# A change to a kernel

A Trainium2 kernel in raw Bass. Each change is traced through the code before it is run; then its result is given, and at the end why.

## The inputs

The reference program's inputs, by name, type and shape:

~~~text
L0_attn_hidden_states: float32 [8, 256, 512]
L0_attn_qkv_w: float32 [12288, 512]
L0_attn_out_w: float32 [512, 4096]
L0_attn_gate_w: float32 [4096, 512]
L0_attn_norm_w: float32 [4096]
L0_ffn_router_w: float32 [512, 16]
L0_ffn_router_b: float32 [16]
L0_ffn_router_bias: float32 [16]
L0_ffn_ew1: float32 [16, 512, 128]
L0_ffn_eb1: float32 [16, 128]
L0_ffn_ew2: float32 [16, 512, 128]
L0_ffn_eb2: float32 [16, 128]
L0_ffn_ew3: float32 [16, 128, 512]
L0_ffn_eb3: float32 [16, 512]
L0_ffn_sw1: float32 [512, 256]
L0_ffn_sb1: float32 [256]
L0_ffn_sw2: float32 [512, 256]
L0_ffn_sb2: float32 [256]
L0_ffn_sw3: float32 [256, 512]
L0_ffn_sb3: float32 [512]
L1_attn_Wqkv: float32 [512, 384]
L1_attn_bqkv: float32 [384]
L1_attn_Wo: float32 [128, 512]
L1_attn_bo: float32 [512]
L1_ffn_A: float32 [64, 16, 512]
L1_ffn_B: float32 [64, 512, 16]
L1_ffn_Wr: float32 [64, 512]
~~~

## The kernel

This version passes the check below. Parts that the changes do not touch are left out, as marked.

~~~python
import math
from contextlib import ExitStack
import numpy as np
import concourse.bass as bass
from concourse import mybir
F32 = mybir.dt.float32
F32R = mybir.dt.float32r
I32 = mybir.dt.int32
ALU = mybir.AluOpType
ACT = mybir.ActivationFunctionType
AX_X = mybir.AxisListType.X
P = 128
B, S, D = 8, 256, 512
T = B * S
NT = T // P
KC = D // P
GT = 512
NG = T // GT
TPG = GT // P
EPS = 1e-5
H, DH = 32, 128
# ... lines 22 to 25 left out
OCOLS = 2 * D
MC = S + P
# ... lines 28 to 54 left out
    def __init__(self, eng, sem, n=0):
        self.eng, self.sem, self.n = eng, sem, n
# ... lines 57 to 67 left out
def three_passes(pe, out, parts, start, stop):
    n = len(parts)
    for i, (wh, wl, mh, ml) in enumerate(parts):
        pe.matmul(out, wh, mh, start=start and i == 0, stop=False, skip_group_check=True)
        pe.matmul(out, wh, ml, start=False, stop=False, skip_group_check=True)
        ins = pe.matmul(out, wl, mh, start=False, stop=stop and i == n - 1, skip_group_check=True)
    return ins
# ... lines 75 to 105 left out
        self.lg, self.sc, self.m0, self.m1 = (
            work[:, i * n:(i + 1) * n].rearrange("p (t e) -> p t e", e=E) for i in range(4))
# ... lines 108 to 123 left out
        first = self.weight[:, 0:n].unsqueeze(1).to_broadcast(full)
# ... lines 125 to 129 left out
    def scores(self, v):
        over_e = [P, NT, E]
        self.chain = c = Chain(v, self.v_side)
        v.wait_ge(self.dma_side, 32)
        c.link(v.tensor_tensor(self.lg, self.logits, self.b.unsqueeze(1).to_broadcast(over_e), ALU.add))
        c.link(v.tensor_reduce(self.red, self.lg, AX_X, ALU.max))
        v.tensor_tensor(self.lg, self.lg, self.red.unsqueeze(2).to_broadcast(over_e),
                        ALU.subtract).then_inc(self.v_shift, 1)
        c.link(v.tensor_scalar(self.weight, self.consts[:, C_TILE:C_TILE + E], -1.0, float(E), ALU.mult, ALU.add))
# ... lines 139 to 249 left out
WBLK = 2 * P
WSEC = 7 * WBLK
RAW = 2 * SEC
HT = T // 2
HTILES = HT // P
# ... lines 255 to 273 stand in the diff
    def __init__(self, kind, m=0):
        self.kind, self.m = kind, m
        self.front, self.first, self.second, self.even, self.odd, self.end = (
            kind.startswith(k) for k in ("front", "first", "second", "even", "odd", "end"))
        self.n = UNITS if self.end else m * 2 + 1 if self.odd else m * 2 if self.even else int(self.second)
        self.u = self.n - 1
# ... lines 280 to 286 stand in the diff
            return 0
        if self.first:
            return first
        if self.second:
            return second
        if self.end:
            return third + both * ((UNITS - 2) // 2)
        return self.m * both + (third - both + (even if self.odd else 0))
    def last(self):
        return self.odd and isinstance(self.m, int) and self.m == UNITS // 2 - 1
    def split(self, what):
        return self.splits + self.SPLIT[self.kind][what]
    def summed(self, what):
        return self.sums + self.SUMMED[self.kind][what]
# ... lines 301 to 307 stand in the diff
        if self.even:
            return {"g": self.m * 2 + 1, "v0": self.m * 3 + 1, "v1": self.m * 3 + 2}.get(what, self.m * 2 + 2)
        if self.odd:
            return {"g": self.m * 3 + 2, "q": self.m * 3 + 3, "k": self.m * 2 + 3}[what]
        return 1 if self.front else 2 if self.first or what in ("g", "v") else 3
    def section(self, j):
        return j + (1 if self.odd else 0)
FRONT = [Round(f"front{h}") for h in range(2)]
FIRST, SECOND, END = (Round(k) for k in ("first", "second", "end"))
def zero(n):
    return isinstance(n, int) and n == 0
def attention(nc, ctx, x_tiles, xn_dram, x1_dram, token_slots, w_pairs, o_pairs, decay, norm_w, router_w,
# ... lines 320 to 322 left out
    def sb(name, shape, dt=F32):
        return ctx.enter_context(nc.sbuf_tensor(name, shape, dt))
    def sem(name):
        return ctx.enter_context(nc.semaphore(name))
    xh_at = -(-nc.sbuf_base // 32) * 32
    xh = sb("xh", [P, 8, 2, GT], F32R)
    xl_at = nc.sbuf_base
# ... lines 330 to 334 left out
    w_in = nc.alloc_sbuf_tensor_at("w_in", [P, 4 * WSEC], F32, offset=wl_at)
# ... lines 336 to 354 stand in the diff
    t5 = sb("t5", [P, GT])
    sq = sb("sq", [P, GT])
# ... lines 357 to 384 left out
    def pair_section(p, j):
        cols = w_pairs[p]
        if j == 2:
            return cols[:, 0:NSEC * SEC].rearrange("q (t r c) -> q t r c", t=2, r=3)[:, :, 2, :]
        return cols[:, NSEC * SEC:WCOLS] if j == "v" else cols[:, 3 * j * SEC:(3 * j + 2) * SEC]
# ... lines 390 to 449 left out
    class Normed:
        def __init__(self, m, buf):
            self.m = m
            self.stat = buf[:, 0:24].rearrange("p (t s) -> p t s", s=6)
            self.mv = buf[:, 24:32].rearrange("p (t s) -> p t s", s=2)
            self.var, self.root, self.rstd, self.shift = (buf[:, 32 + 4 * i:36 + 4 * i] for i in range(4))
        def statistics(self, v, tiles, first=0, arrived=None):
            c = Chain(v, ln_chain, 7 * self.m if self.m < 2 else 14 + 2 * (self.m - 2))
            for t in range(first, TPG):
                if arrived:
                    v.wait_ge(arrived[t], 16)
                ins = v.bn_stats(self.stat[:, t, :], tiles[t])
            c.link(ins)
            for t in range(TPG):
                ins = v.bn_aggr(self.mv[:, t, :], self.stat[:, t, :])
            c.link(ins)
            v.tensor_scalar(self.var, self.mv[:, :, 1], EPS, None, ALU.add).then_inc(ln_var, 1)
        def scale(self, v, tiles):
            c = Chain(v, ln_chain, 7 * self.m + 2 if self.m < 2 else 18 + 5 * (self.m - 2))
            rsqrt(v, ln_root, self.m + 1, c, self.var, self.root, self.rstd)
            for t in range(TPG):
                ins = v.tensor_scalar(tiles[t], tiles[t], self.mv[:, t, 0:1], self.rstd[:, t:t + 1],
                                      ALU.subtract, ALU.mult)
            ins.then_inc(ln_xn, 1)
        def scale_two(self, v, tiles):
            c = Chain(v, ln_chain, 7 * self.m + 2)
            rsqrt(v, ln_root, self.m + 1, c, self.var, self.root, self.rstd)
            v.scalar_tensor_tensor(self.shift, self.mv[:, :, 0], -1.0, self.rstd, ALU.mult, ALU.mult).then_inc(ln_shift, 1)
            for t in range(2):
                ins = v.tensor_scalar(tiles[t], tiles[t], self.mv[:, t, 0:1], self.rstd[:, t:t + 1],
                                      ALU.subtract, ALU.mult)
            ins.then_inc(ln_xn, 1)
        def scale_rest(self, a, tiles):
            a.wait_ge(ln_shift, self.m + 1)
            for t in range(2, TPG):
                ins = a.activation(tiles[t], tiles[t], ACT.Identity, bias=self.shift[:, t:t + 1],
                                   scale=self.rstd[:, t:t + 1])
            ins.then_inc(ln_xa, 1)
        def roots(self, a):
            a.wait_ge(ln_var, self.m + 1)
            a.activation(self.root, self.var, ACT.Sqrt).then_inc(ln_root, 1)
    with ExitStack() as inner:
        ps = [inner.enter_context(nc.psum_tensor(f"bank{i}", [P, GT], F32)) for i in range(8)]
        pj, sc, ot, op = ps[0:3], ps[3:5], ps[5], ps[6:8]
        x_pe_xt, x_a_xh, x_v_xl, x_sum, x_pe_rt, x_a_rt, x_pe_lg, x_v_lg = (
            sem(f"x_{n}") for n in ("pe_xt", "a_xh", "v_xl", "sum", "pe_rt", "a_rt", "pe_lg", "v_lg"))
        p_rw = sem("p_rw")
        ln_var, ln_root, ln_xn, ln_xa, ln_shift, ln_chain = (
            sem(f"ln_{n}") for n in ("var", "root", "xn", "xa", "shift", "chain"))
        dma_z = sem("dma_z")
# ... lines 500 to 506 stand in the diff
        gates = logits[:].rearrange("p (t e) -> p t e", e=E + 1)
        dma_w, dma_o, dma_d = [sem(f"dma_w{i}") for i in range(4)], sem("dma_o"), sem("dma_d")
# ... lines 509 to 514 stand in the diff
        p_comb, p_sq, x_fin, w_lo = (sem(n) for n in ("p_comb", "p_sq", "x_fin", "w_lo"))
        blocks = [Blocks(0, ps[3:8], [gT[:, 0, :], early_sums[0][:], gT[:, 1, :], early_sums[1][:]]),
                  Blocks(1, sc + [pj[0], pj[2]])]
        dma_rows = [sem(f"dma_rows{g}") for g in range(2)]
        def bring(sp, r, what, src):
            place = r.place(what)
            to = w_in[:, place * WSEC:place * WSEC + RAW]
            if what == "g":
                to = to.rearrange("q (t c) -> q t c", t=2)
            sp.dma_start(to, src).then_inc(dma_w[place], 16)
        def bring_values(sp, r, k):
            place = r.place(f"v{k}")
            for t in range(2):
                at = place * WSEC + t * 2 * WBLK
# ... lines 529 to 535 stand in the diff
            def sync(sp):
# ... lines 537 to 620 left out
        def half(h):
            last = h == 1
            def wait(eng, sem_, n):
                eng.wait_ge(sem_, n + h * TOTAL.get(sem_.name, 0))
            if last:
# ... lines 626 to 634 left out
                experts = routed_experts(nc, sem, xh_at, ps, *experts_in, w_at,
                                         lambda eng: wait(eng, pe_p, product_n(END, 1, 4)))
                layer1 = layer_one(nc, sem, xh_at, ps, *layer_one_in, experts["stored"], experts["late"])
# ... lines 638 to 644 stand in the diff
            ysh, ysl = ([[w[:, (2 + i) * WSEC + RAW:(2 + i) * WSEC + RAW + GT] for i in range(2)], [x[:] for x in y]]
# ... lines 646 to 659 left out
            def taken_n(r, what, j):
                if r.end:
                    return r.takes + ("ab", "t5", "a", "c").index(what) + 4 * j + 1
                if what == "v":
                    if r.first and j in early:
                        return (6 if last else 0) + j + 1
                    return r.takes + 19 + (j if r.first else V_ORDER.index(j))
                return r.takes + j * 6 + ("ab", "t5", "a", "e", "c", "b").index(what) + 1 + ahead(r, j)
# ... lines 668 to 678 left out
            def sync(sp):
                lead, rest = experts["sync"](sp) if last else (None, None)
                def run(r):
                    n = r.n
                    if r.end:
# ... lines 684 to 689 left out
                        else:
# ... lines 691 to 695 left out
                            for j in range(2):
                                wait(sp, pe_p, product_n(END, j, 4))
                                bring(sp, FRONT[1], "qk"[j], pair_section(0, j))
                        return
# ... lines 700 to 710 stand in the diff
                    wait(sp, pe_p, product_n(r, 0, 4))
                    if r.even:
                        bring_values(sp, r, 1)
                    elif r.last():
                        bring(sp, r, "q", shared_part(0))
                    else:
# ... lines 717 to 723 stand in the diff
                    elif r.last():
                        bring(sp, r, "k", shared_part(1))
                    else:
                        bring(sp, r, "k", pair_section(n + 1, 1))
# ... lines 728 to 738 stand in the diff
# ... lines 739 to 772 left out
            def tensor(pe):
# ... lines 774 to 829 left out
                def project_v(r, i):
# ... lines 831 to 841 left out
                    for s in range(2):
# ... lines 843 to 845 left out
                        for k in range(KC):
                            b = (k // 2) * 2 + t // TPG
                            c = slice(3 * WSEC + k * 2 * P, 3 * WSEC + (k + 1) * 2 * P)
# ... lines 849 to 879 stand in the diff
                    if t == 0:
                        wait(pe, w_lo, r.o_ready())
# ... lines 882 to 899 left out
                def section(r, j, *ks):
                    for k in ks:
                        product(r, j, k)
                def run(r):
                    if r.first:
# ... lines 905 to 924 left out
                        if last:
# ... lines 926 to 931 stand in the diff
                            wait(pe, v_masks, 1)
                            pe.matmul(ot[:, 0:NT * E], consts[:, C_TRI:C_TRI + P], masks, start=True, stop=True)
                            pe.matmul(op[0][:, 0:NT * E], consts[:, C_ONES:C_ONES + P], masks, start=True,
# ... lines 935 to 953 stand in the diff
# ... lines 954 to 966 left out
                        if r.end:
                            for t in range(TPG, HTILES):
                                if not last:
                                    for i in ((0, 1, 2, 3), (4, 5), (6, 7), ())[t - TPG]:
                                        if i % 4 == 0:
                                            wait(pe, dma_rows[i // 4], 16 * TPG)
                                        if i in (2, 3):
                                            wait(pe, a_c, taken_n(END, "ac"[i - 2], 1))
# ... lines 975 to 988 stand in the diff
                    if r.second:
                        for i in V_ORDER[:3]:
                            project_v(r, i)
# ... lines 992 to 999 stand in the diff
                        section(r, 4, *ORDER[2:])
                all_rounds(pe, run)
                wait(pe, p_sq, 4 * UNITS + 1)
# ... lines 1003 to 1005 left out
                if last:
                    pe.wait_ge(v_b3, 1)
                    pe.wait_ge(a_gt, NG)
# ... lines 1009 to 1015 stand in the diff
                    if t < 2:
                        wait(pe, v_acc, 8 * UNITS - 1 + t)
                    else:
                        wait(pe, v_fin, t - 1)
# ... lines 1020 to 1048 left out
            def scalar(a):
# ... lines 1050 to 1057 left out
                def take(r, j, what):
# ... lines 1059 to 1088 left out
                    src = {"a": pj[0], "c": pj[2], "b": pj[1], "e": t5}[what]
# ... lines 1090 to 1109 left out
                def split(r, what, *pieces):
                    for i in pieces:
                        cols = piece(r.place(what), i)
                        if i == 0 and what == "v":
                            wait(a, dma_w[3], 16 * r.arrived(what))
                        elif i == 0:
                            wait(a, p_comb, r.summed(what))
                        a.copy(wh[:, cols], w_in[:, cols]).then_inc(w_hi, 1)
                def split_o(n, i):
                    if i == 0:
# ... lines 1120 to 1125 stand in the diff
                    a.wait_ge(pe_gt, g + 1)
                    a.copy(gate_t[:, g * GT:(g + 1) * GT], sc[g % 2][0:GROWS, :]).then_inc(a_gt, 1)
                def run(r):
                    u = r.u
                    if r.first:
                        if not last:
# ... lines 1132 to 1142 left out
                            for i in range(12, 16):
                                blocks[0].high(a, i)
# ... lines 1145 to 1150 stand in the diff
                        blocks[h].take_route(a, 0, sc[0])
# ... lines 1152 to 1156 left out
                                norm.roots(a)
# ... lines 1158 to 1163 stand in the diff
                    if r.even:
# ... lines 1165 to 1167 left out
                    if r.end and last:
                        a.wait_ge(dma_b3, 48)
                        a.copy(b3s, b3_raw).then_inc(a_b3, 1)
# ... lines 1171 to 1179 stand in the diff
                        take_v(r, 1)
# ... lines 1181 to 1189 left out
                    if r.end and last:
                        split_o(UNITS, 0)
# ... lines 1192 to 1197 stand in the diff
                    elif r.second:
# ... lines 1199 to 1219 left out
                    if r.end:
                        wait(a, pe_p, product_n(r, 1, 4))
                        for i in range(2):
# ... lines 1223 to 1228 stand in the diff
                    if r.first:
# ... lines 1230 to 1242 left out
                    if r.first and last:
                        wait(a, x_fin, 0)
                    take(r, 2, "a")
# ... lines 1246 to 1256 stand in the diff
                            take_v(r, 2)
# ... lines 1258 to 1304 left out
                for what in "qk":
                    for i in range(4):
                        cols = piece(FRONT[1].place(what), i)
                        if i == 0:
                            a.wait_ge(p_comb, TOTAL["p_comb"] + FRONT[1].summed(what))
# ... lines 1310 to 1320 stand in the diff
                        wait(v, a_c, taken_n(r, "t5", j))
# ... lines 1322 to 1358 left out
                def shared_product(j, t):
# ... lines 1360 to 1363 left out
                    else:
                        wait(v, pe_p, product_n(END, j, 4))
                        src = pj[1]
# ... lines 1367 to 1374 left out
                def run(r):
                    n, u, first, second, end = r.n, r.u, r.first, r.second, r.end
                    if first:
# ... lines 1378 to 1397 left out
                            router.masks(v, v_masks)
# ... lines 1399 to 1428 stand in the diff
                                            ALU.subtract).then_inc(v_b3, 1)
# ... lines 1430 to 1448 left out
                        if end:
# ... lines 1450 to 1454 left out
                            for t in range(TPG, HTILES):
# ... lines 1456 to 1461 left out
                                if t == TPG + 1 and not last:
# ... lines 1463 to 1468 stand in the diff
                        add_out(u, 5)
                        add_out(u, 6)
                        summed(r, 2, "e")
                        add_out(u, 7)
# ... lines 1473 to 1480 stand in the diff
                all_rounds(v, run)
# ... lines 1482 to 1528 left out
            def gpsimd(pool):
# ... lines 1530 to 1533 left out
                def low(r, what, half=h):
                    pieces = 2 if what == "v" else 4
                    for i in range(pieces):
                        pool.wait_ge(w_hi, r.split(what) + (half * TOTAL["w_hi"] - pieces + i + 1))
                        cols = piece(r.place(what), i)
                        pool.tensor_tensor(wl[:, cols], w_in[:, cols], wh[:, cols].bitcast(F32), ALU.subtract).then_inc(
                            w_lo, 1)
# ... lines 1541 to 1551 stand in the diff
                    wait(pool, p_sq, 4 * u + g + 1)
                    c = slice((g // 2) * GT, (g // 2 + 1) * GT)
                    pool.tensor_tensor(sqacc[:, c], sqacc[:, c], sq[:], ALU.add).then_inc(p_sq, 1)
                def run(r):
                    n, u = r.n, r.u
                    if r.end and last:
# ... lines 1558 to 1563 stand in the diff
                        wait(pool, pe_s, 8 * UNITS)
                        pool.memset(wide, 0.0).then_inc(p_gx, 1)
                        pool.wait_ge(p_gx, 2)
                        pool.tensor_copy(wide.rearrange("p t (c e) -> p t c e", e=32)[:, :, :, 0:E + 1],
                                         gates.unsqueeze(2).to_broadcast([P, NT, 3, E + 1])).then_inc(p_gx, 1)
                        add_squares(u, 3)
                        return
# ... lines 1571 to 1578 stand in the diff
                        add_low(FRONT[1], "k", 1)
# ... lines 1580 to 1586 stand in the diff
                            pool.wait_ge(dma_ids, 16)
# ... lines 1588 to 1595 left out
                        send(0)
# ... lines 1597 to 1604 stand in the diff
                    if r.even:
# ... lines 1606 to 1623 left out
                    if r.second and last:
                        pool.wait_ge(v_slots, 1)
# ... lines 1626 to 1632 stand in the diff
                        sent(u)
# ... lines 1634 to 1696 left out
    end = at
    def sb(name, shape, dt=F32):
        nonlocal end
        t = nc.alloc_sbuf_tensor_at(name, shape, dt, offset=end)
        end += 4 * -(-math.prod(shape[1:]) // 8) * 8
        return t
    def pair(name, shape, dt=F32):
        return [sb(f"{name}{i}", shape, dt) for i in range(2)]
    def sem(name):
        return new_sem("e_" + name)
# ... lines 1707 to 1725 left out
    pe_xt, pe_h, pe_o, a_hi, a_hi3, a_xh, a_s, a_hh, a_y, v_lo, v_xl, v_hf, v_hl, v_y, p_lo3, p_cur, p_clear = (
        sem(n) for n in ("pe_xt", "pe_h", "pe_o", "a_hi", "a_hi3", "a_xh", "a_s", "a_hh", "a_y", "v_lo", "v_xl",
                         "v_hf", "v_hl", "v_y", "p_lo3", "p_cur", "p_clear"))
# ... lines 1729 to 1745 left out
    def wait(eng, sem_, n):
        if not isinstance(n, int) or n > 0:
            eng.wait_ge(sem_, n)
# ... lines 1749 to 1941 left out
    end = at
    def sb(name, shape, dt=F32):
        nonlocal end
        t = nc.alloc_sbuf_tensor_at(name, shape, dt, offset=end)
        end += 4 * -(-math.prod(shape[1:]) // 8) * 8
        return t
    def sem(name):
        return new_sem(name)
# ... lines 1950 to 1965 left out
    vt = sb("l1_v", [P, TPG, DH])
    mx = sb("l1_mx", [P, TPG])
    sm = sb("l1_sum", [P, TPG])
    oh = sb("l1_oh", [P, GT], F32R)
    ol = sb("l1_ol", [P, GT], F32R)
# ... lines 1971 to 2027 left out
    for what, g, i in events:
        if what in ("qkv", "part", "hid"):
# ... lines 2030 to 2032 left out
        if what not in ("qkv", "part", "hid") and what not in quiet:
# ... lines 2034 to 2059 left out
        for what, g, i in events:
# ... lines 2061 to 2156 left out
        for c, src in late_cols:
            a.copy(w1h[:, c], w1_late[:, src]).then_inc(a_late, 1)
        for what, g, i in events:
# ... lines 2160 to 2216 left out
        for k, (cols, src) in enumerate(late_cols):
# ... lines 2218 to 2220 left out
        for what, g, i in events:
# ... lines 2222 to 2350 left out
                        v.tensor_tensor(tile, ob[t][:], tile, ALU.add).then_inc(q["v_fin"], 1)
# ... lines 2352 to 2454 left out
~~~

## The check

Each version is built for the chip and then run in the instruction-level simulator with its race detector on. The run must end, and the outputs must be finite and agree with the reference within bounds. A version can fail by a data race, a semaphore race, a deadlock, NaN or inf, wrong values, a read of memory that it has not written, or a refusal by the build. The simulator fills memory that was never written with NaN and refuses most reads of bytes that still belong to an earlier tile. The race detector takes semaphore waits and drains, with what follows from them, as order. Queue order serves between TensorE's matmuls and transposes, except in the row-tile case below; on another engine it does not order a compute instruction's write after an earlier compute instruction's read, whatever the distance. It also counts as data races, when nothing orders them, two engines on one PSUM bank and 32-partition quadrant, reads included; two matmuls from different row tiles of one tiling mode into one bank and quadrant; and two Pool instructions in which different Q7 cores both read or both write the same 16 partitions, the cores being counted from each operand's start partition. A wait on an engine's compute instruction covers its earlier compute instructions. Most reads of SBUF or PSUM bytes last written under another tensor's name are refused, padding included.

## Change 1, to the kernel above

~~~diff
--- before.py
+++ after.py
@@ -255,19 +255,19 @@
 UNITS = NP_
 TOTAL = {"pe_p": 456, "pe_s": 128, "pe_av": 64, "pe_out": 136, "pe_sums": 1, "a_c": 388, "a_sq": 64,
          "a_yh": 68, "a_root2": 1, "w_hi": 294, "w_lo": 294, "v_c": 128, "v_mask": 128, "v_y": 64, "v_yl": 68, "v_acc": 128,
-         "v_sh": 4, "v_var2": 1, "v_fin": 8, "x_fin": 8, "v_nw": 16, "p_comb": 256, "p_sq": 65,
+         "v_sh": 4, "a_s": 256, "v_s": 256, "v_var2": 1, "v_fin": 8, "x_fin": 8, "v_nw": 16, "p_comb": 256, "p_sq": 65,
          "dma_w0": 16 * 24, "dma_w1": 16 * 17, "dma_w2": 16 * 16, "dma_w3": 16 * 23, "dma_o": 16 * 17, "dma_d": 256,
          "dma_again0": 64, "dma_again1": 64}
 ITEMS = ((0, 0), (0, 1), (1, 0), (1, 1), (0, 2), (0, 3), (1, 2), (1, 3))
 class Round:
     SPLIT = {"front0": {"v": 2, "q": 6, "k": 10, "g": 14}, "front1": {"q": 4, "k": 8, "v": 10, "g": 14},
-             "first": {"q": 4, "o": 6, "k": 10}, "second": {"g": 4, "v": 6, "q": 10, "k": 14, "o": 16},
-             "even": {"g": 4, "v0": 8, "v1": 12, "o": 14, "q": 18, "k": 22}, "odd": {"g": 4, "q": 8, "k": 12, "o": 14},
-             "end": {"o": 2}}
+             "first": {"q": 4, "k": 8}, "second": {"o": 2, "g": 6, "v": 8, "q": 12, "k": 16},
+             "even": {"g": 4, "o": 6, "v0": 10, "v1": 14, "q": 18, "k": 22}, "odd": {"o": 2, "g": 6, "q": 10, "k": 14},
+             "end": {"o": 2, "so": 4}}
     SUMMED = {"front0": {"q": 4, "k": 8, "g": 12}, "front1": {"q": 4, "k": 8, "g": 12}, "first": {"q": 4, "k": 8},
               "second": {"g": 4, "q": 8, "k": 12}, "even": {"g": 4, "v0": 8, "v1": 12, "q": 16, "k": 20},
               "odd": {"g": 4, "q": 8, "k": 12}}
-    READY = {"second": (-6, 0, 4, 6), "even": (-6, -2, 4, 12), "odd": (-4, 0, 4), "end": (-6, -2)}
+    READY = {"second": (-4, 0, 6, 8), "even": (-4, 0, 4, 14), "odd": (-4, 0, 6), "end": (-4, 0)}
     PLACE = {"front0": {"q": 0, "k": 1, "g": 2, "v": 3}, "front1": {"q": 0, "k": 1, "g": 2, "v": 3},
              "first": {"q": 0, "k": 1}, "second": {"g": 2, "v": 3, "q": 0, "k": 1},
              "even": {"g": 2, "v0": 3, "v1": 0, "q": 1, "k": 2}, "odd": {"g": 3, "q": 0, "k": 1}}
@@ -280,7 +280,7 @@
         self.products = self.since(0, 25, 50, 35, 56)
         self.takes = self.since(0, 22, 44, 30, 48)
         self.adds = self.since(0, 6, 12, 10, 16)
-        self.splits = self.since(14, 24, 40, 22, 36)
+        self.splits = self.since(14, 22, 38, 22, 36)
         self.sums = self.since(12, 20, 32, 20, 32)
     def since(self, first, second, third, even, both):
         if self.front:
@@ -301,7 +301,7 @@
     def ready(self, j):
         return self.splits + self.READY[self.kind][j]
     def o_ready(self):
-        return self.splits - (8 if self.odd else 4 if self.second else 0)
+        return self.split("o")
     def place(self, what):
         return self.PLACE[self.kind][what]
     def arrived(self, what):
@@ -336,19 +336,31 @@
     xl_s = nc.alloc_sbuf_tensor_at("xl_sums", [P, 4, 2, GT], F32R, offset=acc_at)
     hidden = [nc.alloc_sbuf_tensor_at(f"hidden{j}", [P, 2, GT], F32, offset=at + 4 * 3 * WSEC)
               for j, at in enumerate((w_at, wl_at))]
-    o_in = sb("o_in", [P, OCOLS])
+    qh, kh, vh = sb("qh", [P, 2, S], F32R), sb("kh", [P, 2, P], F32R), sb("vh", [P, 2, DH], F32R)
     oh_at = nc.sbuf_base
     oh = sb("oh", [P, OCOLS], F32R)
+    ol_at = nc.sbuf_base
     ol = sb("ol", [P, OCOLS], F32R)
+    o_in = nc.alloc_sbuf_tensor_at("o_in", [P, OCOLS], F32, offset=ol_at)
     qt_at = nc.sbuf_base
     qT = sb("qT", [P, 2, HT])
+    kt_at = nc.sbuf_base
     kT = sb("kT", [P, 2, HT])
     gT = sb("gT", [P, 2, HT])
+    vt_at = nc.sbuf_base
     vt = sb("vt", [P, HTILES, 2 * DH])
     vt_odd = [nc.alloc_sbuf_tensor_at(f"vt_odd{g}", [P, TPG, 2 * DH], F32, offset=at + 4 * 2 * GT)
               for g, at in enumerate((xh_at, xl_at))]
-    ms = [sb(f"ms{i}", [P, MC]) for i in range(2)]
-    dcur = sb("dcur", [P, 2, MC])
+    ms_at = nc.sbuf_base
+    ms = sb("ms", [P, 2, S])
+    ms2 = sb("ms2", [P, 2, P])
+    msh = sb("msh", [P, 2, S], F32R)
+    dcur = sb("dcur", [P, 2, S])
+    q_lo, k_lo = (nc.alloc_sbuf_tensor_at(n, [P, 2, HT], F32R, offset=at) for n, at in (("q_lo", qt_at), ("k_lo", kt_at)))
+    v_lo = nc.alloc_sbuf_tensor_at("v_lo", [P, HTILES, 2 * DH], F32R, offset=vt_at)
+    v_odd_lo = [nc.alloc_sbuf_tensor_at(f"v_odd_lo{g}", [P, TPG, 2 * DH], F32R, offset=at + 4 * 2 * GT)
+                for g, at in enumerate((xh_at, xl_at))]
+    ms_lo = nc.alloc_sbuf_tensor_at("ms_lo", [P, 2, S], F32R, offset=ms_at)
     yf = sb("yf", [P, GT])
     yh = [sb(f"yh{i}", [P, GT], F32R) for i in range(2)]
     yl = [sb(f"yl{i}", [P, GT], F32R) for i in range(2)]
@@ -500,7 +512,7 @@
         dma_xn = sem("dma_xn")
         dma_x1 = sem("dma_x1_rows")
         s_later = [sem(f"dma_x{g}") for g in (2, 3)]
-        later = [Normed(g, ms[0][:, (g - 2) * 64:(g - 1) * 64]) for g in (2, 3)]
+        later = [Normed(g, ms[:, 0, (g - 2) * 64:(g - 1) * 64]) for g in (2, 3)]
         side = far[:, 2 * D:4 * D]
         consts, rrows = side[:, 0:C_ALL], side[:, C_ALL:C_ALL + 2 * E]
         small = side[:, C_ALL + 2 * E:C_ALL + 2 * E + 2 * NT * GROUPS + NT + E]
@@ -509,6 +521,7 @@
         dma_x = [sem(f"dma_again{i}") for i in range(2)]
         pe_p, pe_s, pe_av, pe_out, pe_sums = (sem(n) for n in ("pe_p", "pe_s", "pe_av", "pe_out", "pe_sums"))
         a_c, a_sq, a_yh, a_root2, w_hi = (sem(n) for n in ("a_c", "a_sq", "a_yh", "a_root2", "w_hi"))
+        a_s, v_s = sem("a_s"), sem("v_s")
         v_c, v_mask, v_y, v_yl, v_acc, v_sh, v_var2, v_fin, v_chain, v_nw = (
             sem(n) for n in ("v_c", "v_mask", "v_y", "v_yl", "v_acc", "v_sh", "v_var2", "v_fin", "v_chain",
                              "v_nw"))
@@ -529,7 +542,7 @@
                 to = w_in[:, at:at + 2 * WBLK].rearrange("q (f c) -> q f c", f=2)
                 sp.dma_start(to, values_part(r.m, t, k)).then_inc(dma_w[place], 16)
         def front():
-            first = [Normed(g, ms[0][:, 64 * g:64 * g + 64]) for g in range(2)]
+            first = [Normed(g, ms[:, 0, 64 * g:64 * g + 64]) for g in range(2)]
             s_x = [[sem(f"dma_x0_{t}") for t in range(TPG)], sem("dma_x1")]
             s_id, s_small = sem("dma_ident"), sem("dma_small")
             r_raw = yf[:, 0:KC * E].rearrange("p (k e) -> p k e", k=KC)
@@ -638,7 +651,7 @@
             else:
                 refill = blocks[1]
             soh, sol, so_in = (w[:, 2 * WSEC:2 * WSEC + RAW] for w in (wh, wl, w_in))
-            msq = ms[1][:, 0:3 * HTILES].rearrange("p (i t) -> p i t", i=3)
+            msq = ms2[:, 0, 0:3 * HTILES].rearrange("p (i t) -> p i t", i=3)
             mean, root, rs = msq[:, 0, :], msq[:, 1, :], msq[:, 2, :]
             xbuf = [gT[:, i // 2, (i % 2) * D:(i % 2 + 1) * D] for i in range(4)]
             xbuf += [vt[:, 2 * i:2 * i + 2, :].rearrange("p t c -> p (t c)") for i in range(4)]
@@ -700,11 +713,8 @@
                     if r.even:
                         wait(sp, pe_p, r.products)
                         bring_values(sp, r, 0)
-                    if not r.first:
-                        wait(sp, w_lo, r.o_ready())
-                    sp.dma_start(o_in[:], o_pairs[n]).then_inc(dma_o, 16)
                     if r.first:
-                        sp.dma_start(dcur[:], decay[n]).then_inc(dma_d, 16)
+                        sp.dma_start(dcur[:], decay[n][:, :, 0:S]).then_inc(dma_d, 16)
                         if not last:
                             wait(sp, pe_p, values_n(r, 3))
                             bring(sp, SECOND, "v", pair_section(1, "v"))
@@ -717,7 +727,7 @@
                         bring(sp, r, "q", pair_section(n + 1, 0))
                     if not r.first:
                         wait(sp, v_mask, 8 * n)
-                        sp.dma_start(dcur[:], decay[n]).then_inc(dma_d, 16)
+                        sp.dma_start(dcur[:], decay[n][:, :, 0:S]).then_inc(dma_d, 16)
                     wait(sp, pe_p, product_n(r, 1, 4))
                     if r.even:
                         bring(sp, r, "q", pair_section(n + 1, 0))
@@ -728,11 +738,13 @@
                     wait(sp, pe_p, product_n(r, 2, 4))
                     if r.even:
                         bring(sp, r, "k", pair_section(n + 1, 1))
-                    elif r.last():
-                        wait(sp, w_lo, END.o_ready())
+                    elif not r.last():
+                        bring(sp, SECOND if r.first else Round("even", r.m + 1), "g", pair_section(n + 1, 2))
+                    sp.dma_start(o_in[:], o_pairs[n]).then_inc(dma_o, 16)
+                    if r.last():
+                        wait(sp, w_lo, END.splits)
+                        wait(sp, dma_o, 16 * UNITS)
                         sp.dma_start(so_in, shared_o).then_inc(dma_o, 16)
-                    else:
-                        bring(sp, SECOND if r.first else Round("even", r.m + 1), "g", pair_section(n + 1, 2))
                     if r.even:
                         wait(sp, pe_p, product_n(r, 4, 4))
                         bring(sp, Round("odd", r.m), "g", pair_section(n + 1, 2))
@@ -849,31 +861,41 @@
                             parts.append((xh[:, b, k % 2, tok], xl(b)[:, k % 2, tok], wh[:, c], wl[:, c]))
                         ins = three_passes(pe, pj[bank][:, s * 2 * P:(s + 1) * 2 * P], parts, s == 0, True)
                     ins.then_inc(pe_p, 1)
-                def scores(r, i):
-                    hd, b = ITEMS[i]
-                    s0 = b * S
-                    if i == 0:
+                def pieces(u, g, r=None):
+                    hd, b = ITEMS[2 * g]
+                    if r:
                         wait(pe, a_c, taken_n(r, "b", 0))
-                    if i == 2:
-                        wait(pe, a_c, r.takes)
-                    pe.matmul(sc[i % 2][:, 0:S], kT[:, hd, s0:s0 + P], qT[:, hd, s0:s0 + S], start=True, stop=True)
-                    pe.matmul(sc[i % 2][:, S:MC], kT[:, hd, s0 + P:s0 + S], qT[:, hd, s0 + P:s0 + S],
-                              start=True, stop=True).then_inc(pe_s, 1)
+                    if r is None or not r.first:
+                        wait(pe, v_mask, u * 8 + (2 * g - 1))
+                    for i in range(2):
+                        c = slice((b + i) * S + P, (b + i + 1) * S)
+                        ins = pe.matmul(sc[1][:, i * P:(i + 1) * P], kT[:, hd, c], qT[:, hd, c], start=True, stop=True)
+                    ins.then_inc(pe_s, 1)
+                def scores(u, g):
+                    hd, b = ITEMS[2 * g]
+                    wait(pe, v_s, u * 16 + (4 * g + 2))
+                    for i in range(2):
+                        s0 = (b + i) * S
+                        ins = three_passes(pe, sc[0][:, i * S:(i + 1) * S],
+                                           [(kh[:, i, :], k_lo[:, hd, s0:s0 + P], qh[:, i, :], q_lo[:, hd, s0:s0 + S])],
+                                           i == 0, True)
+                    ins.then_inc(pe_s, 1)
                 def values(r, g):
                     u = r.u
                     if g == 0:
                         wait(pe, a_c, r.takes)
                     else:
                         wait(pe, a_sq, 4 * u + g)
-                    for i in (2 * g, 2 * g + 1):
-                        hd, b = ITEMS[i]
+                    wait(pe, v_s, u * 16 + (4 * g + 4))
+                    for i in range(2):
+                        hd, b = ITEMS[2 * g + i]
                         c, out = slice(hd * DH, (hd + 1) * DH), ot[:, (b % 2) * S:(b % 2 + 1) * S]
-                        wait(pe, v_mask, 8 * u + i + 1)
-                        v0, v1 = (vt_odd[b // 2][:, 2 * (b % 2) + k, c] if r.even or r.end else
-                                  vt[:, 2 * b + k, c] for k in range(2))
-                        pe.matmul(out, v0, ms[i % 2][:, 0:S], start=True, stop=False, skip_group_check=True)
-                        ins = pe.matmul(out[:, P:S], v1, ms[i % 2][:, S:MC], start=False, stop=True,
-                                        skip_group_check=True)
+                        if r.even or r.end:
+                            low, v1 = v_odd_lo[b // 2][:, 2 * (b % 2), c], vt_odd[b // 2][:, 2 * (b % 2) + 1, c]
+                        else:
+                            low, v1 = v_lo[:, 2 * b, c], vt[:, 2 * b + 1, c]
+                        three_passes(pe, out, [(vh[:, i, :], low, msh[:, i, :], ms_lo[:, i, :])], True, False)
+                        ins = pe.matmul(out[:, P:S], v1, ms2[:, i, :], start=False, stop=True, skip_group_check=True)
                     ins.then_inc(pe_av, 1)
                 def project_out(r, t):
                     u = r.u
@@ -926,6 +948,7 @@
                             project_v(r, 0)
                             project_v(r, 1)
                         section(r, 1, *ORDER)
+                        pieces(0, 0, r)
                         section(r, 2, *ORDER[:4])
                         if last:
                             masks = router.lg.rearrange("p t e -> p (t e)")
@@ -935,19 +958,22 @@
                                       stop=True).then_inc(pe_pre, 1)
                         section(r, 2, *ORDER[4:])
                     else:
-                        section(r, 0, 1, 5)
+                        section(r, 0, 1)
+                        pieces(r.u, 1)
+                        section(r, 0, 5)
                         values(r, 0)
-                        scores(r, 2)
-                        scores(r, 3)
-                        section(r, 0, 6, 2, 7)
+                        scores(r.u, 1)
+                        section(r, 0, 6)
+                        pieces(r.u, 2)
+                        section(r, 0, 2, 7)
                         values(r, 1)
-                        scores(r, 4)
-                        scores(r, 5)
-                        section(r, 0, 3, 4)
+                        scores(r.u, 2)
+                        section(r, 0, 3)
+                        pieces(r.u, 3)
+                        section(r, 0, 4)
                         section(r, 1, 1)
                         values(r, 2)
-                        scores(r, 6)
-                        scores(r, 7)
+                        scores(r.u, 3)
                         section(r, 1, 5)
                         project_out(r, 0)
                         section(r, 1, 6)
@@ -975,14 +1001,14 @@
                                         refill.transpose(pe, i)
                                 project_out(r, t)
                             return
+                        pieces(r.n, 0, r)
                         section(r, 2, 1, 5)
                         for t, k in zip(range(TPG, HTILES), (6, 2, 7, 3)):
                             project_out(r, t)
                             section(r, 2, k)
                         section(r, 2, 4)
                     if r.first and last:
-                        scores(r, 0)
-                        scores(r, 1)
+                        scores(0, 0)
                         project_v(r, 2)
                         project_v(r, 3)
                         return
@@ -992,8 +1018,7 @@
                     if r.even:
                         section(r, 3, *ORDER)
                         section(r, 4, 1, 5)
-                    scores(r, 0)
-                    scores(r, 1)
+                    scores(r.n, 0)
                     if r.second:
                         project_v(r, V_ORDER[3])
                     if r.even:
@@ -1009,7 +1034,7 @@
                     pe.wait_ge(v_gt, NG)
                 def shared_out(t):
                     if t == 0:
-                        wait(pe, w_lo, END.split("o"))
+                        wait(pe, w_lo, END.split("so"))
                         wait(pe, v_yl, 4 * UNITS + 2)
                     if t == TPG:
                         wait(pe, v_yl, 4 * UNITS + 4)
@@ -1120,6 +1145,28 @@
                         wait(a, dma_o, n * 16 + 16)
                     high, raw = (soh, so_in) if isinstance(n, int) and n == UNITS else (oh, o_in)
                     a.copy(high[:, i * D:(i + 1) * D], raw[:, i * D:(i + 1) * D]).then_inc(w_hi, 1)
+                def high_kq(u, g, r=None):
+                    hd, b = ITEMS[2 * g]
+                    if r:
+                        wait(a, a_c, taken_n(r, "b", 0))
+                    if last or g or not zero(u):
+                        wait(a, pe_s, u * 8 + 2 * g)
+                    both = [x[:, hd, b * S:(b + 2) * S].rearrange("p (i c) -> p i c", i=2) for x in (kT, qT)]
+                    a.copy(kh[:], both[0][:, :, 0:P]).then_inc(a_s, 1)
+                    a.copy(qh[:], both[1]).then_inc(a_s, 1)
+                def high_v(r, g):
+                    u = r.u
+                    hd, b = ITEMS[2 * g]
+                    if g == 0:
+                        wait(a, a_c, r.takes)
+                    if last or g or not zero(u):
+                        wait(a, pe_av, 4 * u + g)
+                    v = vt_odd[b // 2][:] if r.even or r.end else vt[:, 2 * b:2 * b + 4, :]
+                    v = v.rearrange("p (i k) c -> p i k c", k=2)[:, :, 0, hd * DH:(hd + 1) * DH]
+                    a.copy(vh[:], v).then_inc(a_s, 1)
+                def high_ms(u, g):
+                    wait(a, v_mask, u * 8 + (2 * g + 2))
+                    a.copy(msh[:], ms[:]).then_inc(a_s, 1)
                 def gates_high(g):
                     if g == 0:
                         wait(a, pe_s, 8 * UNITS)
@@ -1145,6 +1192,10 @@
                             a.wait_ge(dma_xn, 16 * HTILES)
                         else:
                             split(FRONT[h], "v", 0, 1)
+                    if not r.first:
+                        high_v(r, 0)
+                        high_ms(u, 0)
+                        high_kq(u, 1)
                     take(r, 0, "ab")
                     take(r, 0, "t5")
                     if r.first:
@@ -1158,6 +1209,9 @@
                     else:
                         square(u, 0)
                         y_high(u, 0)
+                        high_v(r, 1)
+                        high_ms(u, 1)
+                        high_kq(u, 2)
                     if r.even:
                         split(r, "g", 0, 1)
                     take(r, 0, "a")
@@ -1171,9 +1225,15 @@
                     if not r.first:
                         square(u, 1)
                         y_high(u, 1)
+                        high_v(r, 2)
+                        high_ms(u, 2)
+                        high_kq(u, 3)
                     take(r, 0, "c")
                     if not r.end:
                         take(r, 0, "b")
+                    if not r.first:
+                        split_o(u, 0)
+                        split_o(u, 1)
                     if r.first and last:
                         router.exponentials(a)
                         take_v(r, 0)
@@ -1192,6 +1252,8 @@
                         split_o(UNITS, 1)
                     if not r.first:
                         square(u, 2)
+                        high_v(r, 3)
+                        high_ms(u, 3)
                     take(r, 1, "t5")
                     if r.first and last:
                         split(FRONT[h], "g", 0, 1, 2, 3)
@@ -1223,6 +1285,7 @@
                             split_o(UNITS, i)
                         return
                     take(r, 1, "b")
+                    high_kq(r.n, 0, r)
                     if r.second or r.odd:
                         split(r, "q", 0, 1)
                     take(r, 2, "ab")
@@ -1246,11 +1309,7 @@
                     if r.second or r.odd:
                         split(r, "k", 2, 3)
                     take(r, 2, "e")
-                    if not r.first:
-                        wait(a, pe_out, r.n * 8)
-                    split_o(r.n, 0)
                     take(r, 2, "c")
-                    split_o(r.n, 1)
                     take(r, 2, "b")
                     if r.first:
                         if last:
@@ -1310,11 +1369,40 @@
                         a.copy(wh[:, cols], w_in[:, cols]).then_inc(w_hi, 1)
             def vector(v):
                 (lead_rows, lead_weights), rest = experts["vector"](v) if last else ((None, None), None)
-                def mask(u, i):
-                    wait(v, pe_s, 8 * u + i + 1)
-                    if i == 0:
+                def mask_pieces(u, g):
+                    wait(v, pe_s, u * 8 + (2 * g + 1))
+                    if g == 0:
                         wait(v, dma_d, 16 * u + 16)
-                    v.tensor_tensor(ms[i % 2][:], sc[i % 2][:, 0:MC], dcur[:, ITEMS[i][0], :], ALU.mult).then_inc(v_mask, 1)
+                    if last or g or not zero(u):
+                        wait(v, pe_av, 4 * u + g)
+                    v.tensor_tensor(ms2[:], sc[1][:, 0:2 * P].rearrange("p (i c) -> p i c", i=2),
+                                    dcur[:, ITEMS[2 * g][0], 0:P].unsqueeze(1).to_broadcast([P, 2, P]),
+                                    ALU.mult).then_inc(v_mask, 1)
+                def mask(u, g):
+                    wait(v, pe_s, u * 8 + (2 * g + 2))
+                    v.tensor_tensor(ms[:], sc[0][:].rearrange("p (i c) -> p i c", i=2),
+                                    dcur[:, ITEMS[2 * g][0], :].unsqueeze(1).to_broadcast([P, 2, S]),
+                                    ALU.mult).then_inc(v_mask, 1)
+                def low_kq(u, g):
+                    hd, b = ITEMS[2 * g]
+                    raw, low = ([x[:, hd, b * S:(b + 2) * S].rearrange("p (i c) -> p i c", i=2) for x in both]
+                                for both in ((kT, qT), (k_lo, q_lo)))
+                    wait(v, a_s, u * 16 + (4 * g + 1))
+                    v.tensor_tensor(low[0][:, :, 0:P], raw[0][:, :, 0:P], kh[:].bitcast(F32), ALU.subtract).then_inc(v_s, 1)
+                    wait(v, a_s, u * 16 + (4 * g + 2))
+                    wait(v, pe_s, u * 8 + (2 * g + 1))
+                    v.tensor_tensor(low[1], raw[1], qh[:].bitcast(F32), ALU.subtract).then_inc(v_s, 1)
+                def low_v(r, g):
+                    hd, b = ITEMS[2 * g]
+                    raw, low = (vt_odd[b // 2][:], v_odd_lo[b // 2][:]) if r.even or r.end else (
+                        x[:, 2 * b:2 * b + 4, :] for x in (vt, v_lo))
+                    raw, low = (x.rearrange("p (i k) c -> p i k c", k=2)[:, :, 0, hd * DH:(hd + 1) * DH]
+                                for x in (raw, low))
+                    wait(v, a_s, r.u * 16 + (4 * g + 3))
+                    v.tensor_tensor(low, raw, vh[:].bitcast(F32), ALU.subtract).then_inc(v_s, 1)
+                def low_ms(u, g):
+                    wait(v, a_s, u * 16 + (4 * g + 4))
+                    v.tensor_tensor(ms_lo[:], ms[:], msh[:].bitcast(F32), ALU.subtract).then_inc(v_s, 1)
                 def summed(r, j, what):
                     if what == "c":
                         wait(v, pe_p, product_n(r, j, 6))
@@ -1399,30 +1487,42 @@
                         else:
                             later[1].scale(v, tiles[1])
                             v.wait_ge(ln_xn, 4)
+                        low_kq(0, 0)
                         summed(r, 2, "c")
                         summed(r, 2, "e")
                         if last:
                             wait(v, pe_pre, 1)
                             router.count(v, ot[:, 0:NT * E], op[0][:, 0:NT * E])
                     else:
+                        low_v(r, 0)
+                        low_ms(u, 0)
+                        low_kq(u, 1)
                         gated(u, 0)
-                        mask(u, 2)
-                        mask(u, 3)
+                        mask_pieces(u, 1)
+                        mask(u, 1)
                         summed(r, 0, "c")
                         y_low(u, 0)
+                        low_v(r, 1)
+                        low_ms(u, 1)
+                        low_kq(u, 2)
                         summed(r, 0, "e")
                         gated(u, 1)
-                        mask(u, 4)
-                        mask(u, 5)
+                        mask_pieces(u, 2)
+                        mask(u, 2)
                         y_low(u, 1)
+                        low_v(r, 2)
+                        low_ms(u, 2)
+                        low_kq(u, 3)
                         if second and last:
                             router.place(v, slot_of, v_slots)
                         if end:
                             shared_product(0, 1)
                             shared_product(0, 0)
                         gated(u, 2)
-                        mask(u, 6)
-                        mask(u, 7)
+                        mask_pieces(u, 3)
+                        mask(u, 3)
+                        low_v(r, 3)
+                        low_ms(u, 3)
                         if end and last:
                             v.wait_ge(a_b3, 1)
                             v.tensor_tensor(b3s[64:GROWS, :], b3_raw[64:GROWS, :], b3s[64:GROWS, :].bitcast(F32),
@@ -1463,6 +1563,7 @@
                                     low_shared(0, 0)
                                     low_shared(0, 1)
                             return
+                        low_kq(n, 0)
                         norm_weights(n)
                         add_out(u, 4)
                         summed(r, 2, "c")
@@ -1473,8 +1574,8 @@
                     if r.even:
                         summed(r, 3, "c")
                         summed(r, 3, "e")
+                    mask_pieces(n, 0)
                     mask(n, 0)
-                    mask(n, 1)
                     if r.even:
                         summed(r, 4, "c")
                         summed(r, 4, "e")
@@ -1541,11 +1642,11 @@
                 def add_low(r, what, half=h):
                     add(r, what, half)
                     low(r, what, half)
-                def low_o(r):
-                    high, out, src = (soh, sol, so_in) if r.end else (oh, ol, o_in)
+                def low_o(r, what="o"):
+                    high, out, src = (soh, sol, so_in) if what == "so" else (oh, ol, o_in)
                     for i in range(2):
                         c = slice(i * GT, (i + 1) * GT)
-                        wait(pool, w_hi, r.split("o") + (i - 1))
+                        wait(pool, w_hi, r.split(what) + (i - 1))
                         pool.tensor_tensor(out[:, c], src[:, c], high[:, c].bitcast(F32), ALU.subtract).then_inc(w_lo, 1)
                 def add_squares(u, g):
                     wait(pool, a_sq, 4 * u + g + 1)
@@ -1558,6 +1659,7 @@
                         add_squares(u, 0)
                         add_squares(u, 1)
                         low_o(r)
+                        low_o(r, "so")
                         add_squares(u, 2)
                         pool.wait_ge(dma_ids, 32)
                         pool.tensor_scalar(token_at[:], token_at[:], T, None, ALU.add).then_inc(table_in, 1)
@@ -1571,8 +1673,9 @@
                     if r.end:
                         add_squares(u, 0)
                         add_squares(u, 1)
+                        low_o(r)
                         add_squares(u, 2)
-                        low_o(r)
+                        low_o(r, "so")
                         add_squares(u, 3)
                         refill.sums(pool)
                         add_low(FRONT[1], "q", 1)
@@ -1580,7 +1683,6 @@
                         return
                     if r.first:
                         add_low(r, "q")
-                        low_o(r)
                         add_low(r, "k")
                         if last:
                             pool.wait_ge(dma_z, 16)
@@ -1597,8 +1699,10 @@
                     if r.even:
                         add_low(r, "g")
                         add_squares(u, 1)
+                        low_o(r)
                     else:
                         add_squares(u, 1)
+                        low_o(r)
                         add_low(r, "g")
                     if r.second:
                         low(r, "v")
@@ -1626,7 +1730,6 @@
                         pool.wait_ge(v_gates, 1)
                         pick(u, n)
                         send(0)
-                    low_o(r)
                     if r.second and last:
                         pool.wait_ge(ids_out, u * 32 + 16)
                         send(1)
~~~

### Trace

1. Inventory in diff order.
- TOTAL gains a_s and v_s, 256 each. SPLIT, READY, `self.splits` and `o_ready` are renumbered.
- Buffers: `qh, kh, vh, msh, ms2` are new; `ms` and `dcur` are reshaped. `o_in` now lies on `ol`; `q_lo, k_lo, v_lo, v_odd_lo, ms_lo` lie on qT, kT, vt, vt_odd, ms.
- Normed scratch moves to `ms[:, 0, ...]`, msq to `ms2`.
- SP: the `o_in` DMA moves behind `product_n(r, 2, 4)`; decay is cut to S columns.
- PE: `pieces` (bank sc[1]), `scores` (sc[0]) and `values` (ot) are rewritten. `pieces(0, 0, r)` and `pieces(r.n, 0, r)` stand after section 1.
- ACT: `high_kq`, `high_v`, `high_ms`; split_o moves into section 0. DVE: `mask_pieces`, `mask` and the lows. Pool: low_o moves.

2. Split counts. First has q and k, 8 splits, so second starts at 14+8=22. Second has o2, g6, v8, q12, k16, giving 38. Even has 22 and odd 14, both 36. END starts at 38+7*36=290 and its "so" ends at 294, the TOTAL. READY for even is (-4, 0, 4, 14): odd's q is 10 of 14, k 14, then g 4 and v1 14. Pool's order (even: g, squares, o; else: squares, o, g) agrees. The ACT place of g in second and odd is left out.

3. Does the DMA into `o_in` overwrite `ol` while PE reads it? SP waits `product_n(r, 2, 4)`. PE runs `section(r, 2, 4)` after project_out(4..7), and the Trainium skill's TensorE page has matmuls start and complete in program order. That wait therefore covers unit n-1. For oh, the removed `wait(a, pe_out, r.n * 8)` has a substitute: split_o(u) stands after round r's takes, whose products follow the previous round's project_out. In low_o, each half is written in place under the name ol after ACT's w_hi for that half, and the next reader of `o_in` follows a new DMA.

4. dma_o: the shared DMA waits `dma_o, 16 * UNITS` = 256, so no two loads are in flight there. Other loads are separated by the PE chain through w_lo.

5. Space: out go 4096 + 3072 + 3072 = 10240 bytes; in come 2048+1024+1024+2048+1024+2048+2048 = 11264. Growth is 1024 bytes per partition; the whole cannot be formed.

6. Semaphore numbers of a unit. pe_s: pieces g makes 2g+1, scores g makes 2g+2. v_mask likewise. a_s: kq 4g+1 and 4g+2, v 4g+3, ms 4g+4; v_s the same. For g=1, `low_kq` waits a_s 5, 6 and pe_s 3; scores waits v_s 6; values waits v_s 8. For g=3 the last is 16, and 16 units give 256.

7. Overwrites in place. `low[1]` replaces qT, whose second blocks `pieces` reads; `wait(v, pe_s, u * 8 + (2 * g + 1))` closes it. k_lo replaces only columns 0:P of a block, while pieces reads P:S. ms, ms2 and msh are rewritten after `wait(v, pe_av, 4 * u + g)`, directly or through v_mask. kh and qh are rewritten after pe_s 8u+2g. vh has pe_av.

8. PSUM flags. In scores, i=0 starts and clears the bank's bits; i=1 with start False writes columns 256:512, whose bits are clear, so its first pass overwrites. In pieces both start, but nothing accumulates afterwards. In values, start clears the bank, three passes fill 256 columns, and the v1 product adds on P:S. Bank sc[1] is protected by v_mask 8u+2g-1: for u=1, g=0 that is 7, mask_pieces(0, 3).

9. Deadlock within a round, g=1: ACT high_v(0), high_ms(0), high_kq(1); PE product 1, pieces(1), product 5, values(0), scores(1); DVE low_v(0), low_ms(0), low_kq(1), gated(0), mask_pieces(1), mask(1). Each wait is met by something earlier. g=2 needs mask_pieces(1) and pieces(2), also earlier. The waits inside `take` for a qT piece are left out; group g still ends at pe_s 8u+2g+2, as item 2g+1 did.

10. Who writes what `pieces(n, 0, r)` reads? It reads `kT[:, hd, c]` and `qT[:, hd, c]` with hd 0 and batches 0 and 1. Sections go q=0, k=1, g=2: `"qk"[j]` with `pair_section(0, j)`, and places 0 and 1. The only a_c wait is `taken_n(r, "b", 0)` = r.takes + 0*6 + 6 (+ahead), the last take of section 0. The k takes have numbers r.takes+7 to +12 (+ahead); the "a" take of section 1 is r.takes+9 (+ahead).

11. Did the old position cover this? scores(r, 0) stood after `section(r, 2, ...)`. Products of section 2 must reuse banks pj[0], pj[1], pj[2], from which takes a, b and c of section 1 read, so bank reuse carried the k takes. The new call stands between `section(r, 1, *ORDER)` and section 2. PE issues it straight after product 4 of section 1.

12. Could section 1 itself imply the k takes? "b" reads pj[1], and its final content needs a product of this same section; section 1 cannot wait for its own "b". For "a", END shows `wait(pe, a_c, taken_n(END, "ac"[i - 2], 1))` before pj[0] and pj[2] are reused, so the end of section 1's products does not by itself cover them. The bodies of `product` and the destinations of `take` are left out, so which take fills hd 0, tokens 0:512 is not shown.

13. First trip, u=0, r first: the v_mask wait is skipped by `if r is None or not r.first`. PE waits for section 0's last take and reads kT, while ACT may be at the takes of section 1, writing kT. No v_s or a_s wait stands there. In later rounds v_mask 8n-1 concerns the previous unit and does not help. ACT's high_kq waits the same stale a_c value, though it stands after `take(r, 1, "b")`.

14. Remaining places: engine operands are legal, with one PSUM input in each mask and SBUF in the lows. `decay[n][:, :, 0:S]` reused as 0:P for the second diagonal depends on the decay layout, which is not printed.

15. Weighing. Counts, reuse and bank flags close. What stays open is the moved `pieces(n, 0, r)`: its wait names section 0's last take, while half its operands come from section 1 and the section 2 products that formerly carried them now come later. The forecast is an unordered access on kT between ACT's take and PE's read, met in the first round. The left-out `product` waits are the main doubt.

Verdict before the run: it fails with a data race (chance of passing: 36 in 100).

### Result

The version passed the check. It also gave the right result on a Trainium2 chip.

## Why change 1 passed

A near version failed with a semaphore race:

~~~text
SemaphoreRace: Activation (I-9536) waits for semaphore $125 dma_o >= 256, which can be met by SP (I-345) (incremented it to 256) and also by SP (I-347) (incremented it to 272): on hardware the wait may pass after either.
~~~

From that version to this one:

~~~diff
--- before.py
+++ after.py
@@ -744,4 +744,5 @@
                     if r.last():
                         wait(sp, w_lo, END.splits)
+                        wait(sp, dma_o, 16 * UNITS)
                         sp.dma_start(so_in, shared_o).then_inc(dma_o, 16)
                     if r.even:
~~~

The easiest place to break is `dma_o`. The load of unit 15's `o_in` now comes late and takes the semaphore to 256; the load into `so_in` takes it to 272. ACT waits with `wait(a, dma_o, n * 16 + 16)`, which is 256 for unit 15. The near version ordered the second load only by `wait(sp, w_lo, END.splits)`. Before the change, "o" was the last entry of "odd" in `SPLIT`, so that count included the low part of unit 15's o weights, which needs the first load landed. Now "o" belongs to "end", after `END.splits`. Hence the message: `dma_o >= 256` can be met by I-345 or by I-347. `wait(sp, dma_o, 16 * UNITS)` makes SP see the full 256 first. The deciding rule is from the message and from the Trainium skill's DMA page: two DMAs in flight must not share one semaphore on which a wait names the earlier one's count, because the later one's partial increments can fill the earlier count.

The early `pieces(n, 0, r)` likely holds because group 0 of `ITEMS` is head 0, and `pair_section` takes the first two thirds of triple `j`. That reads as q and k of head j, with index 2 collecting the third part of both triples as g. `taken_n(r, "b", 0)` then covers both operands.

The trace in hindsight. Step 10 went wrong: "Sections go q=0, k=1, g=2". It took the letters in `"qk"[j]` for the tensors computed, without checking the columns. `cols[:, 3 * j * SEC:(3 * j + 2) * SEC]` and `"q (t r c) -> q t r c", t=2, r=3` with `[:, :, 2, :]` point to three parts per head. On `a_c`, both the old `scores` and ACT's new `high_kq` wait only for `taken_n(r, "b", 0)` before head 0, which fits that layout. Steps 11 to 13 inherit the error: the takes of section 1 are then head 1's, which `pieces(0, 0, r)` does not read. The suspected race on `kT` is not in the passing version. Step 4 quoted the right guard and closed it properly, but did not say that `wait(sp, w_lo, END.splits)` had lost its cover when "o" moved to "end".

To carry over. When a load moves later and another load shares its semaphore, recount whether the waits between them still imply that the first has fully landed. Before calling an early read unordered, work out from the slicing which section produces the operand, not from the section's letter.
